# A change to a kernel

A Trainium2 kernel in raw Bass. Each change is traced through the code before it is run; then its result is given, and at the end why.

## The inputs

From the reference program:

~~~python
kernel_name = 'mk_adaln_d1_jaxref_r8_4675e3'
~~~

The reference program's inputs, by name, type and shape:

~~~text
L0_attn_x: float32 [16, 256, 128]
L0_attn_Wq: float32 [8, 128, 16]
L0_attn_bq: float32 [8, 16]
L0_attn_Wk: float32 [8, 128, 16]
L0_attn_bk: float32 [8, 16]
L0_attn_Wv: float32 [8, 128, 16]
L0_attn_bv: float32 [8, 16]
L0_attn_Wc2q: float32 [8, 16, 8]
L0_attn_bc2q: float32 [8, 8]
L0_attn_Wo: float32 [128, 128]
L0_attn_bo: float32 [128]
L0_attn_g1: float32 [128]
L0_attn_beta1: float32 [128]
L0_attn_g2: float32 [128]
L0_attn_beta2: float32 [128]
L0_attn_W1: float32 [128, 512]
L0_attn_b1: float32 [512]
L0_attn_Wm: float32 [512, 8]
L0_attn_bm: float32 [8]
L0_attn_Wqo: float32 [8, 512]
L0_attn_bqo: float32 [512]
L0_attn_W2: float32 [512, 128]
L0_attn_b2: float32 [128]
L0_ffn_W_exp: float32 [128, 512]
L0_ffn_b_exp: float32 [512]
L0_ffn_up_weights: float32 [9, 256, 2, 2]
L0_ffn_up_bias: float32 [512]
L0_ffn_down_weights: float32 [9, 256, 2, 2]
L0_ffn_W_con: float32 [512, 128]
L0_ffn_b_con: float32 [128]
L0_ffn_down_bias: float32 [128]
L0_c: float32 [16, 128]
L0_wmod: float32 [128, 768]
~~~

## The kernel

This version passes the check below. Parts that the changes do not touch are left out, as marked.

~~~python
from contextlib import ExitStack
import concourse.bass as bass
from concourse import mybir
F32 = mybir.dt.float32
F16 = mybir.dt.float16
ALU = mybir.AluOpType
ACT = mybir.ActivationFunctionType
AX = mybir.AxisListType
P = 128
B, S, D = 16, 256, 128
H, HD, NQ = 8, 16, 8
FF = 512
PB = 2
PAIRS = B // PB
TOK = PB * S
T = TOK // P
CH = FF // P
STAGES = 9
BLOCK_STAGES = 7
# ... lines 20 to 43 left out
LAST = {
# ... lines 45 to 47 left out
    "act": "T_f2 T_f3 P_e1/1 P_at/0 P_at/1 P_x1/0 P_x1/1 P_sin/0 P_sin/1 P_tanh/1 P_tanh/0 P_qe/0 "
           "P_qe/1 T_z/0 T_z/1 T_f0/0 T_f0/1 T_f1/0 T_f1/1 T_f2/0 T_f2/1 T_f3/0 T_f3/1",
    "dve": "P_o0/0 P_o1/1 P_u/0 P_u/1 P_x1/0 P_x1/1 T_out P_qm/0 P_rr/0 P_qm/1 P_rr/1 P_tanh/0 "
# ... lines 51 to 57 stand in the diff
A_sum A_agg A_var A_rstd A_xh A_tp h_ready A_qkmm A_qk1 A_qk2 A_n2 A_qk3 A_rn A_qn A_qmm q_ready A_kmm k_ready
A_vmm v_ready A_hi A_lo A_tq A_tk qf_ready kf_ready
fid_mm sin_done tile_read cw_mm exp_done av_done o_ready
P_tO P_rec P_at P_tat P_atF P_umm P_s1 P_g1 P_v1 P_r1 P_xh1 P_tx1 P_x1F P_qmm P_qm P_rr P_sin P_tanh P_qe
# ... lines 62 to 71 stand in the diff
        eng.wait_ge(sem, count)
def build(nc, a, out):
    ctx = ExitStack()
    with ctx:
        def sb(name, shape, dt=F32):
            return ctx.enter_context(nc.sbuf_tensor(name, shape, dt))
        def pb(name, shape, dt=F32):
            return ctx.enter_context(nc.psum_tensor(name, shape, dt))
        s = {name: ctx.enter_context(nc.semaphore(name)) for name in SEMS}
        ident = sb("ident", [P, P])
# ... lines 82 to 89 left out
        wup = sb("wup", [P, FF])
        wdn = sb("wdn", [P, CH, P])
        cols = sb("cols", [P, 14])
        bup = sb("bup", [P, CH])
# ... lines 94 to 98 left out
        BQ, BK, BV, BO, G1, BETA1, B1, UPB = 0, 1, 2, 3, 4, 5, 6, 10
# ... lines 100 to 103 left out
        rows = [sb(f"rows{i}", [P, PB, 4, D]) for i in range(2)]
# ... lines 105 to 135 left out
        sines = sb("sines", [P, 2, 1024])
# ... lines 137 to 139 left out
        at_T = sb("at_T", [P, T, D])
        at_F = sb("at_F", [P, TOK])
        xh1 = sb("xh1", [P, T, D])
        x1_F = sb("x1_F", [P, TOK])
# ... lines 144 to 150 left out
        vv = sb("vv", [P, T, D])
        xB = sb("xB", [P, T, D])
        x2 = sb("x2", [P, T, D])
        x2c = sb("x2c", [P, T, D])
        z = sb("z", [P, T, D])
        h2_F = sb("h2_F", [P, TOK])
        g_F = sb("g_F", [P, CH, TOK])
        o_T = sb("o_T", [P, T, D])
        score = [pb(f"score{i}", [P, 1024]) for i in range(2)]
        av = pb("av", [P, 512])
        ca_ = pb("chainA", [P, 512])
        cp_ = pb("chainP", [P, 512])
# ... lines 163 to 185 stand in the diff
        bcast1 = xh1[:, 3, :]
        sT = x2[:, 0, 0:B]
        wqT = x2[:, 1, :]
        wkT = x2[:, 2, :]
        blk = x2[:, 3, 0:64]
        bc2q_row = x2[:, 3, 64:128]
        wm = x2c[:, 0, 0:CH * NQ].rearrange("p (c q) -> p c q", c=CH)
# ... lines 193 to 200 left out
        vec16 = vv[0:B, :, :]
        b1_cols = o_T[:, :, :]
        one = sb("one", [1, 1])
# ... lines 204 to 206 left out
        head_mask = sb("head_mask", [P, H])
        wc2q = sb("wc2q", [P, NQ])
# ... lines 209 to 218 stand in the diff
        def batches(h):
            return range(PB) if h is None else range(h, h + 1)
        def tile_slice(h):
            return slice(0, T) if h is None else slice(2 * h, 2 * h + 2)
        def batch_slice(h):
            return slice(0, PB) if h is None else slice(h, h + 1)
# ... lines 225 to 245 left out
        def last_step(chain_p, chain_t, step):
            if "/" not in step:
                chain_t(step, PAIRS - 2, 0)
            else:
                step, h = step.split("/")
# ... lines 251 to 269 stand in the diff
            with eng.If(unmet > 0):
                with eng.Fori(0, PAIRS // 2) as i:
# ... lines 272 to 276 left out
        def _(sp):
            def load(dst, src, sem="w_first"):
                sp.dma_start(dst, src).then_inc(s[sem], 16)
            def rest(dst, src):
                load(dst, src, "w_rest")
            def x_load(dst, sem, n, at):
                sp.dma_start(dst[:, :, :], x_d[at]).then_inc(s[sem], 16)
# ... lines 284 to 291 left out
            at = 0
# ... lines 293 to 299 left out
            load(wc2q[:, :], a["L0_attn_Wc2q"].rearrange("h d q -> (h d) q"))
            load(bc2q_row, a["L0_attn_bc2q"].rearrange("h q -> (h q)").partition_broadcast(P))
            load(wv[:, :].rearrange("f (h d) -> f h d", h=H), a["L0_attn_Wv"].rearrange("h f d -> f h d"))
            for j, name in enumerate(("L0_attn_g2", "L0_attn_beta2", "L0_ffn_b_con", "L0_ffn_down_bias")):
                rest(vec16[:, j, :], a[name].partition_broadcast(B))
            rest(w1, a["L0_attn_W1"])
            rest(wm, a["L0_attn_Wm"].rearrange("(c k) q -> k c q", c=CH))
# ... lines 307 to 332 stand in the diff
                mod_in(n, base)
            def mod_in(n, base=0):
                need(sp, s["h_ready"], n)
                sp.dma_start(modA[:, :, :], mod_cols[:, bass.ds(PB * (n - base), PB), 0:3]).then_inc(s["modA_in"], 16)
            def prev_in(n, q, base=0):
                need(sp, s["P_xB"], n)
                x_load(x_p, "xp_in", n, n - base)
# ... lines 340 to 343 left out
            def modP_in(n, base=0):
                need(sp, s["T_h2"], n)
                sp.dma_start(modP[:, :, :], mod_cols[:, bass.ds(PB * (n - base), PB), 3:5]).then_inc(s["modP_in"], 16)
            def queries_out(n, q):
                sp.wait_ge(s["q_ready"], n + 1)
                for h in range(H):
                    at = 32 * (h % 4)
                    sp.dma_start(q_R[q][at:at + HD, h // 4, :], q_F[q][HD * h:HD * h + HD, :])\
                      .then_inc(s["qR_in"], 16)
            def keys_out(n, q):
                sp.wait_ge(s["k_ready"], n + 1)
                for h in range(H):
                    at = 32 * (h % 4)
                    sp.dma_start(k_R[q][at:at + HD, h // 4, :], k_F[HD * h:HD * h + HD, :])\
                      .then_inc(s["kR_in"], 16)
            def store(n, base=0):
                sp.wait_ge(s["T_out"], n + 1)
                sp.dma_start(out_d[n - base], o_T[:, :, :]).then_inc(s["stored"], 16)
            def body(n, q, prev, last, nxt):
                for step in PLAN["sp"].split():
# ... lines 364 to 370 left out
                        prev_in(n, q)
                    elif step == "queries" and nxt:
# ... lines 373 to 406 stand in the diff
                body(2 * i + 2, 0, True, True, True)
                body(2 * i + 3, 1, True, True, True)
# ... lines 409 to 412 left out
            for h in range(PB):
                sp.wait_ge(*due("T_out", PAIRS, h))
                sp.dma_start(out_d[PAIRS - 1][:, tile_slice(h), :], o_T[:, tile_slice(h), :])\
                  .then_inc(s["stored"] if h else s["L_stored"], 16)
            sp.wait_ge(s["L_stored"], 16)
            sp.wait_ge(s["stored"], 16 * (PAIRS + 1))
# ... lines 419 to 425 left out
            general_pass(sp, general, lambda: sp.wait_ge(s["stored"], 16 * (2 * PAIRS + 1)))
        @block.tensor
        def _(pe):
            mm = nc.tensor.matmul
            def transposes(bank, tiles, eye=ident, first=0):
                for t, tile in enumerate(tiles, first):
                    last = nc.tensor.transpose(bank[:, P * t:P * t + P], tile, eye[:, :])
                return last
            def first_products():
                pe.wait_ge(s["w_ident"], 4)
                pe.wait_ge(s["pr_silu"], 1)
                nc.tensor.transpose(cp_[:, 0:B], c_silu, ident[0:B, 0:B]).then_inc(s["pr_mm"], 1)
                chain_a("A_h", 0, 0)
                pe.wait_ge(s["pr_ev"], 1)
# ... lines 440 to 444 left out
                last.then_inc(s["pr_mm"], 1)
                pe.wait_ge(s["w_first"], 16 * FIRST_LOADS)
                transposes(cx_, [wq[:, :], wk[:, :]])
                nc.tensor.transpose(av[:, 0:14], vec_rows, ident[0:14, 0:14]).then_inc(s["pr_mm"], 1)
                pe.wait_ge(s["pr_ev"], 3)
                mm(score[0][:, 512:513], wo[:, :], cols[:, BV:BV + 1], start=True, stop=True)\
                        .then_inc(s["pr_mm"], 1)
                pe.wait_ge(s["pr_ev"], 5)
                mm(score[0][:, 0:64], wqT, blk, start=True, stop=True)
                mm(score[0][:, 64:128], wkT, blk, start=True, stop=True)
                mm(score[0][:, 128:192], bcasts, blk, start=True, stop=True)
                mm(score[0][:, 192:256], bcast1, blk, start=True, stop=True).then_inc(s["pr_mm"], 1)
            def rest_transposes():
                pe.wait_ge(s["w_rest"], 16 * REST_LOADS)
                transposes(cx_, [w1[:, P * c:P * c + P] for c in range(CH)]).then_inc(s["pr_mm"], 1)
                for c in range(CH):
# ... lines 461 to 469 stand in the diff
                    mm(av[:, 0:NQ], w1T[:, P * c:P * c + P], wm[:, c, :], start=c == 0, stop=c == CH - 1)
                for c in range(CH):
                    last = mm(av[:, NQ:2 * NQ], b1_cols[:, c, :], wm[:, c, :], start=c == 0, stop=c == CH - 1)
                last.then_inc(s["pr_mm"], 1)
                pe.wait_ge(s["pr_ev"], 8)
# ... lines 475 to 487 stand in the diff
                    need(pe, s["qf_ready"], n)
                    need(pe, s["T_g"], CH * (n - 2))
                    transposes(ca_, [xh[:, t, :] for t in range(T)]).then_inc(s["A_tp"], 1)
                elif step == "A_qk":
                    pe.wait_ge(s["h_ready"], n + 1)
                    if first(n):
                        pe.wait_ge(s["pr_ev"], 6)
# ... lines 495 to 497 left out
                elif step == "A_q":
                    pe.wait_ge(s["A_qk1"], n + 1)
                    mm(ca_[:, :], wq[:, :], h_F[q][:, :], start=True, stop=True).then_inc(s["A_qmm"], 1)
                elif step == "A_k":
                    pe.wait_ge(s["q_ready"], n + 1)
                    mm(ca_[:, :], wk[:, :], h_F[q][:, :], start=True, stop=True).then_inc(s["A_kmm"], 1)
# ... lines 504 to 508 left out
                elif step in ("A_tk", "A_tq"):
                    side = step == "A_tk"
                    pe.wait_ge(s["v_ready" if side else "kf_ready"], n + 1)
                    pe.wait_ge(s["A_lo"], 2 * n + 2 - side)
                    for g in range(2):
                        for t in range(T):
                            at = H * t + 4 * g
# ... lines 516 to 519 left out
            def chain_p(step, n, q, h=None):
                bank = bank_p(h)
# ... lines 522 to 569 left out
            def chain_t(step, n, q, h=None, alone=False):
                bank = bank_t(h)
# ... lines 572 to 597 left out
            def norm_rows(n, m):
# ... lines 599 to 603 left out
                for u in range(2):
                    for k in range(2):
                        c = H * (2 * (m // 4) + k) + 2 * (m % 4) + u
                        at = S * u + P * k
# ... lines 608 to 610 left out
            def shifts(n, q, m):
# ... lines 612 to 614 left out
                for u in range(2):
                    h = 2 * (m % 4) + u
                    for k in range(2):
                        at = 32 * (h % 4)
# ... lines 619 to 623 left out
            def cosines(n, q, m):
# ... lines 625 to 628 left out
                for k in range(2):
                    for u in range(2):
                        h = 2 * (m % 4) + u
                        at = 32 * (h % 4)
# ... lines 633 to 636 left out
            def dots(n, q, m, general=False):
# ... lines 638 to 644 left out
                for k in range(2):
                    for u in range(2):
                        h = 2 * (m % 4) + u
                        at = 512 * u + S * k
# ... lines 649 to 653 left out
                        else:
                            for i in range(2):
                                half = score[m % 2][:, at + P * i:at + P * i + P]
# ... lines 657 to 671 left out
            def body(n, q, prev, last, nxt, general=False):
# ... lines 673 to 685 left out
                for k in range(2 * TILES):
                    if k < TILES:
                        if general:
                            norm_rows(n, k)
                        cosines(n, q, k)
# ... lines 691 to 710 stand in the diff
                body(2 * i + 2, 0, True, True, True)
                body(2 * i + 3, 1, True, True, True)
            body(PAIRS - 2, 0, True, True, True)
            body(PAIRS - 1, 1, True, True, False)
            for step in LAST["pe"].split():
# ... lines 716 to 725 left out
            mm(av[0:1, 0:1], n_good[:, :], ones_col[:, :], start=True, stop=True).then_inc(s["flag_mm"], 1)
            general_pass(pe, general)
        @block.scalar
        def _(act):
            fn = nc.scalar.activation
            act.wait_ge(s["ones_ready"], 1)
            act.wait_ge(s["w_mod"], 16 * 2)
            fn(c_silu, c_sb, ACT.Silu).then_inc(s["pr_silu"], 1)
            def chain_a(step, n, q):
                if step == "A_h":
                    if first(n):
                        act.wait_ge(s["pr_mod"], 1)
# ... lines 738 to 741 left out
                    for b in range(PB):
                        src = ca_[:, S * b:S * b + S]
# ... lines 744 to 758 left out
                elif step in ("A_hk", "A_hq"):
                    side = int(step == "A_hk")
# ... lines 761 to 789 left out
            def chain_t(step, n, q, h=None, alone=False):
# ... lines 791 to 797 left out
                elif step != "T_out":
                    c = int(step[3])
                    act.wait_ge(*due("T_up", CH * n + c + 1, h, c + 1))
                    fn(g_F[:, c, toks(h)], bank_up(h, c, alone)[:, toks(h)], ACT.Gelu, bias=bup[:, c:c + 1])\
                        .then_inc(sem("T_g", h), 1)
            def body(n, q, prev, last, nxt, general=False):
# ... lines 804 to 817 left out
                for k in range(2 * TILES):
                    m = k % TILES
                    if k < TILES:
# ... lines 821 to 824 left out
                        need(act, s["tile_read"],
                             2 * TILES * n + m - 1 if m >= 2 else 2 * TILES * (n - 1) + m + TILES - 1)
                        fn(sines[:, m % 2, :], score[m % 2][:, :], ACT.Sin, scale=SIN_SCALE).then_inc(s["sin_done"], 1)
                    else:
# ... lines 829 to 834 stand in the diff
            body(1, 1, True, False, True)
            with act.Fori(0, (PAIRS - 4) // 2) as i:
# ... lines 837 to 840 left out
            for step in LAST["act"].split():
# ... lines 842 to 856 left out
        def _(dve):
# ... lines 858 to 868 left out
            def taken(n_mm):
                dve.wait_ge(s["pr_mm"], n_mm)
            def scalars():
                taken(1)
                v.tensor_copy(sT, cp_[:, 0:B]).then_inc(s["pr_ev"], 1)
# ... lines 874 to 878 left out
                v.tensor_copy(mod_cols[:, :, 1], score[1][:, B:2 * B]).then_inc(s["pr_ev"], 1)
                taken(3)
                v.tensor_copy(cols[:, :], av[:, 0:14]).then_inc(s["pr_ev"], 1)
                v.tensor_copy(x2[:, 1:3, :].rearrange("p a b -> p (a b)"), cx_[:, 0:256]).then_inc(s["pr_ev"], 1)
                dve.wait_ge(s["pr_ev"], 3)
# ... lines 884 to 886 left out
                v.tensor_tensor(blk.rearrange("p (h q) -> p h q", h=H), wc2q[:, :].unsqueeze(1).broadcast_to([P, H, NQ]),
                                head_mask[:, :].unsqueeze(2).broadcast_to([P, H, NQ]), ALU.mult)\
                    .then_inc(s["pr_ev"], 1)
                taken(4)
                v.tensor_tensor(rec[:, 0:1], score[0][:, 512:513], cols[:, BO:BO + 1], ALU.add).then_inc(s["pr_bo"], 1)
                dve.wait_ge(s["pr_bo"], 1)
                v.tensor_scalar(mod_cols[:, :, 2], mod_cols[:, :, 1], rec[:, 0:1], None, ALU.add)\
                        .then_inc(s["pr_mod"], 1)
                taken(5)
                v.tensor_copy(wqk[:, :], score[0][:, 0:P])
                v.tensor_tensor(bqk_row[:, :].rearrange("p (s c) -> p s c", s=2),
                                score[0][:, P:2 * P].rearrange("p (s c) -> p s c", s=2),
                                bc2q_row.unsqueeze(1).broadcast_to([P, 2, 64]), ALU.add).then_inc(s["pr_ev"], 1)
            def gates():
                dve.wait_ge(s["w_rest"], 16 * REST_LOADS)
                v.tensor_scalar(gate_s, gate, 0.0, 2.0, ALU.is_ge, ALU.mult)
                v.scalar_tensor_tensor(gate_rows[:, 0:2, :], gate, -1.0, gate, ALU.mult, ALU.max)
                v.tensor_tensor(vec16[:, 2, :], vec16[:, 2, :], vec16[:, 3, :], ALU.add).then_inc(s["pr_c"], 1)
                dve.wait_ge(s["pr_c"], 1)
                v.tensor_scalar(gate, gate_rows[:, 0:2, :], 0.25, None, ALU.max).then_inc(s["pr_c"], 1)
                dve.wait_ge(s["pr_c"], 2)
                v.scalar_tensor_tensor(gate_s, gate_s, -1.0, gate, ALU.add, ALU.mult).then_inc(s["pr_c"], 1)
                dve.wait_ge(s["pr_c"], 3)
                v.tensor_tensor(gate_rows[:, 0, :], gate_s[:, 0, :], vec16[:, 0, :], ALU.mult)
                v.tensor_tensor(gate_rows[:, 1, :], gate_s[:, 0, :], vec16[:, 1, :], ALU.mult)
                v.tensor_copy(gate_rows[:, 2, :], gate_s[:, 1, :])
                v.tensor_tensor(gate_rows[:, 3, :], gate_s[:, 1, :], vec16[:, 2, :], ALU.mult).then_inc(s["pr_rows"], 1)
            def rest_weights():
                for i in range(CH):
                    v.tensor_scalar(b1_cols[:, i, :], ident[:, :], 0.0, cols[:, B1 + i:B1 + i + 1], ALU.mult, ALU.add)
                taken(6)
# ... lines 918 to 954 stand in the diff
                for t in tiles_in(h):
                    last = v.bn_stats(stat[c][:, t, :], tiles[t])
# ... lines 957 to 962 left out
                v.tensor_tensor(mean, even, odd, ALU.add).then_inc(sem(sem_agg, h), 1)
                dve.wait_ge(*due(sem_agg, 3 * n + 1, h, 1))
                v.scalar_tensor_tensor(square, square, 0.25, square, ALU.mult, ALU.mult).then_inc(sem(sem_agg, h), 1)
                v.tensor_scalar(mean, mean, 0.5, None, ALU.mult).then_inc(sem(sem_agg, h), 1)
# ... lines 967 to 976 left out
            def chain_a(step, n, q):
# ... lines 978 to 984 left out
                elif step == "A_qk":
                    dve.wait_ge(s["A_qkmm"], n + 1)
                    need(dve, s["A_qn"], 2 * n)
                    v.tensor_tensor(qk[:, :, :, :], ca_[:, :].rearrange("p (t s c) -> p s t c", t=T, s=2),
                                    bqk_row[:, :].rearrange("p (s c) -> p s c", s=2).unsqueeze(2)
                                    .broadcast_to([P, 2, T, 64]), ALU.add).then_inc(s["A_qk1"], 1)
# ... lines 991 to 1001 left out
                elif step in ("A_lk", "A_lq"):
                    side = int(step == "A_lk")
# ... lines 1004 to 1014 left out
            def chain_p(step, n, q, h=None):
                bank, ts, bs, am = bank_p(h), tile_slice(h), batch_slice(h), amps(h)
# ... lines 1017 to 1108 left out
            def maxima(n, m):
# ... lines 1110 to 1116 left out
                v.tensor_scalar(top[:, :], shrink[:, 0:4], -1.0, None, ALU.mult).then_inc(s["G_neg"], 1)
            def body(n, q, prev, last, nxt, general=False):
# ... lines 1119 to 1129 left out
                if general:
                    v.tensor_tensor(norms[:, :], n2c[:, :], rn[:, :], ALU.mult).then_inc(s["G_norm"], 1)
                for k in range(2 * TILES):
# ... lines 1133 to 1137 left out
                    if k < TILES:
                        dve.wait_ge(s["sin_done"], TILES * n + m + 1)
                        need(dve, s["av_done"], 4 * n)
                        v.scalar_tensor_tensor(prob[:, m, :], sines[:, m % 2, :], 10.0, score[m % 2][:, :],
                                               ALU.add, ALU.mult).then_inc(s["tile_read"], 1)
                    else:
                        dve.wait_ge(s["cw_mm"], TILES * n + m + 1)
# ... lines 1145 to 1154 stand in the diff
                    scalars()
# ... lines 1156 to 1167 stand in the diff
                body(2 * i + 2, 0, True, True, True)
                body(2 * i + 3, 1, True, True, True)
            body(PAIRS - 2, 0, True, True, True)
            body(PAIRS - 1, 1, True, True, False)
            for step in LAST["dve"].split():
# ... lines 1173 to 1185 left out
            v.tensor_reduce(n_good[:, :], good[:, :], AX.X, ALU.add).then_inc(s["flag_sum"], 1)
            dve.wait_ge(s["flag_mm"], 1)
            v.tensor_scalar(flag[:, :], av[0:1, 0:1], 96.0 * P - 0.5, None, ALU.is_lt).then_inc(s["flag_ready"], 1)
            general_pass(dve, general)
        @block.gpsimd
        def _(pool):
            g = nc.gpsimd
            g.memset(ident[:, :], 0.0).then_inc(s["w_ident"], 1)
# ... lines 1194 to 1197 left out
            for eye in (ident, ident16):
                g.affine_select(out=eye[:, :], in_=eye[:, :], compare_op=ALU.not_equal, fill=1.0,
                                base=0, pattern=[[-1, P]], channel_multiplier=1).then_inc(s["w_ident"], 1)
            g.affine_select(out=head_mask[:, :], in_=head_mask[:, :], compare_op=ALU.is_ge, fill=0.0,
                            base=0, pattern=[[-HD, H]], channel_multiplier=1).then_inc(s["w_ident"], 1)
            pool.wait_ge(s["w_ident"], 6)
# ... lines 1204 to 1215 stand in the diff
                if step == "A_stats":
                    pool.wait_ge(s["A_var"], n + 1)
                    power(rstd["A"][:, :], var["A"][:, :], s["A_rstd"])
                elif step == "A_n2":
                    pool.wait_ge(s["A_qk3"], n + 1)
                    for side in (1, 0):
                        half = slice(32 * side, 32 * side + 32)
                        power(rn[:, half], n2c[:, half], s["A_rn"])
                        pool.wait_ge(s["A_rn"], 2 * n + 2 - side)
# ... lines 1225 to 1255 left out
            def body(n, q, prev, last, nxt, general=False):
# ... lines 1257 to 1264 left out
                        elif step[0] == "A" and nxt:
                            chain_a(step, n + 1, 1 - q)
# ... lines 1267 to 1283 stand in the diff
                body(2 * i + 2, 0, True, True, True)
                body(2 * i + 3, 1, True, True, True)
            body(PAIRS - 2, 0, True, True, True)
            body(PAIRS - 1, 1, True, True, False)
            for step in LAST["pool"].split():
# ... lines 1289 to 1317 left out
~~~

## The check

Each version is built for the chip and then run in the instruction-level simulator with its race detector on. The run must end, and the outputs must be finite and agree with the reference within bounds. A version can fail by a data race, a semaphore race, a deadlock, NaN or inf, wrong values, a read of memory that it has not written, or a refusal by the build. The simulator fills memory that was never written with NaN and refuses most reads of bytes that still belong to an earlier tile.

## Change 1, to the kernel above

~~~diff
--- before.py
+++ after.py
@@ -51,7 +51,7 @@
            "P_tanh/1 P_y/0 P_v/0 P_y/1 P_x2/0 P_v/1 P_x2/1 P_z/0 P_z/1 T_out/0 T_out/1",
     "pool": "P_o0/0 P_u/0 P_o1/1 P_u/1 P_y/0 P_y/1 P_x2/0 P_x2/1 P_z/0 P_z/1",
 }
-STAGE_SLOTS = "0 2 4 5 8 9 11"
+FOLD_SLOTS = "0 1 2 3 4 5 6 7"
 SEMS = """
 w_mod w_first w_rest w_zero w_ident w_mask ones_ready
 x_in modA_in modP_in xp_in rows_in kR_in qR_in stored
@@ -62,10 +62,10 @@
 P_tqe P_qeF P_ymm P_s2 P_g2 P_v2 P_r2d P_v P_vG P_xB P_x2 P_x2c P_s3 P_g3 P_v3 P_r3d P_z
 T_z T_h2 T_up T_g T_y T_yG T_out
 G_norm G_row G_shrink G_scaled G_done G_dots G_max G_neg flag_good flag_sum flag_mm flag_ready
-pr_c pr_silu pr_mm pr_ev pr_bo pr_mod pr_rows pr_done pr_pe
+pr_c pr_silu pr_mm pr_ev pr_bo pr_mod pr_rows pr_done
 LP_tat LP_atF LP_umm LP_sum LP_agg LP_var LP_rstd LP_xh1 LP_tx1 LP_x1F LP_qmm LP_qm LP_rr LP_sin LP_tanh LP_qe
 LP_tqe LP_qeF LP_ymm LP_v LP_xB LP_x2 LP_x2c LP_z L_stored LT_z LT_h2 LT_up LT_g LT_y LT_out
-b_row up_in0 up_in1 up_in2 dn_in0 dn_in1 bf_up bf_b bf_dn
+w_fold f_eye f_mats f_cols f_cross f_diag f_up f_y f_dn f_z f_bias f_mu f_md
 """.split()
 def need(eng, sem, count):
     if not isinstance(count, int) or count > 0:
@@ -163,23 +163,28 @@
         cx_ = pb("chainX", [P, 512])
         ca16 = ca_[:, :].bitcast(F16)
         rows_dram = nc.dram_tensor("gate_rows", [B, 4 * D], F32, kind="Internal").ap()
-        ring = sb("ring", [P, 3, 1024])
-        up_w = [ring[:, i, :] for i in range(3)]
-        dn_w = [g_F[:, 2 * i:2 * i + 2, :].rearrange("p a b -> p (a b)") for i in range(2)]
+        up_rows = sb("up_rows", [BLOCK_STAGES * CH, 2 * P])
+        dn_rows = sb("dn_rows", [BLOCK_STAGES * CH, 2 * P])
+        cross_rows = sb("cross_rows", [8, 4 * P])
+        pair_eye = sb("pair_eye", [P, P // 2])
+        up_cols = sb("up_cols", [P, 2, BLOCK_STAGES * CH])
+        dn_cols = sb("dn_cols", [P, 2, BLOCK_STAGES * CH])
+        cross_cols = sb("cross_cols", [P, 4, 2, 2, 2])
+        crossings = sb("crossings", [P, 2, CH * CH])
+        up_mats = [sb(f"up_mats{i}", [P, CH, P]) for i in range(2)]
+        dn_mats = [sb(f"dn_mats{i}", [P, CH, P]) for i in range(2)]
+        up_diag = sb("up_diag", [P, CH * CH, P])
+        dn_diag = g_F[:, :, :].rearrange("p c (a i) -> p (c a) i", i=P)
+        y_up = sb("y_up", [P, CH, P + 1])
+        z_dn = sb("z_dn", [P, CH, P])
+        wcon = sb("wcon", [P, CH * D])[:, :]
+        bias_parts = sb("bias_parts", [P, CH, CH])
+        bias_sum = sb("bias_sum", [P, CH])
         wmod = prob[:, 0, 0:6 * D]
         w1 = o_F[:, 0, :]
         w1T = o_F[:, 1, :]
-        wcon = sines[:, 0, 0:512]
-        wcon_t = x2[:, :, :].rearrange("p t d -> p (t d)")
         w2 = sines[:, 1, 0:512]
-        prod_up = h2_F[:, :], at_T[:, :, :].rearrange("p t d -> p (t d)")
         b_blocks = at_F[0:CH, 0:P]
-        bexp = x1_F[0:1, :]
-        b_w = [rows[1][0:CH, :, :, :].rearrange("p b r (h w) -> p (b r h w)", h=1).rearrange("p (j w) -> p j w", j=4),
-               sb("b_w", [CH, BLOCK_STAGES - 4, 2 * P])[:, :, :]]
-        prod_blocks = [sb(f"prod_blocks{i}", [CH, P]) for i in range(2)]
-        prod_dn = z[:, :, :].rearrange("p t d -> p (t d)"), xh1[:, :, :].rearrange("p t d -> p (t d)")
-        prod_b = [o_T[0:1, :, :].rearrange("p t d -> p (t d)"), vv[0:1, :, :].rearrange("p t d -> p (t d)")]
         c_sb = xh1[0:B, 0, :]
         c_silu = xh1[0:B, 1, :]
         bcasts = xh1[:, 2, :]
@@ -209,10 +214,8 @@
         x_d = a["L0_attn_x"].rearrange("b s d -> (b s) d").rearrange("(n t p) d -> n p t d", t=T, p=P)
         out_d = out.rearrange("b s d -> (b s) d").rearrange("(n t p) d -> n p t d", t=T, p=P)
         block = ctx.enter_context(nc.Block())
-        FIRST_LOADS, REST_LOADS = 14, 16
-        EARLY_STAGES = 3
-        *slots, FOLDED_AT = [int(k) for k in STAGE_SLOTS.split()]
-        STAGE_AT = {k: EARLY_STAGES + i for i, k in enumerate(slots)}
+        FIRST_LOADS, REST_LOADS, FOLD_LOADS = 14, 11, 7
+        FOLD_AT = {int(k): i for i, k in enumerate(FOLD_SLOTS.split())}
         FIRST = 0
         def tiles_in(h):
             return range(T) if h is None else range(2 * h, 2 * h + 2)
@@ -251,19 +254,26 @@
                 (chain_t if step[0] == "T" else chain_p)(step, PAIRS - 1, 1, int(h))
         def first(n):
             return isinstance(n, int) and n == FIRST
-        def pairs_of(x, st):
-            return x.rearrange("p (n c j) -> p n c j", c=2, j=st)
-        def products(op, y, w, prods, transposed, stage, step):
-            st = 2 ** stage
-            how = "p (n j c r) -> p r n c j" if transposed else "p (n j r c) -> p r n c j"
-            wv_ = w[0:y.shape[0], :].rearrange(how, j=st, r=2, c=2)
-            for r in range(2):
-                op.tensor_tensor(pairs_of(prods[r], st), pairs_of(y, st), wv_[:, r], ALU.mult).then_inc(step, 1)
-        def sums(op, y, prods, stage, step):
-            st = 2 ** stage
-            for r in range(2):
-                pv = pairs_of(prods[r], st)
-                op.tensor_tensor(pairs_of(y, st)[:, :, r, :], pv[:, :, 0, :], pv[:, :, 1, :], ALU.add).then_inc(step, 1)
+        def stage_mats_of(op, mats, cols_of, stage, up, made):
+            wide = [P, CH, 2, P // 2]
+            column = cols_of[:, :, CH * stage:CH * stage + CH]
+            if stage == (BLOCK_STAGES - 1 if up else 0):
+                how = "p b (v k) -> p b v k" if up else "p b (k v) -> p b k v"
+                eye, col = pair_eye[:, :].unsqueeze(1), column.rearrange("p v b -> p b v")
+                eye, col = (eye.unsqueeze(1), col.unsqueeze(3)) if up else (eye.unsqueeze(3), col.unsqueeze(2))
+                if not up:
+                    wide = [P, CH, P // 2, 2]
+                op.tensor_tensor(mats[:, :, :].rearrange(how, v=2), eye.broadcast_to(wide), col.broadcast_to(wide),
+                                 ALU.mult).then_inc(made, 1)
+                return
+            st = 2 ** (stage if up else stage - 1)
+            wide = [P, CH, P // (4 * st), st]
+            places = mats[:, :, :].rearrange("p b (a n v j) -> p a v b n j", a=2, v=2, j=st)
+            eyes = pair_eye[:, :].rearrange("p (n a j) -> p a n j", a=2, j=st)
+            for i in range(4):
+                last = op.tensor_tensor(places[:, i // 2, i % 2], eyes[:, i // 2].unsqueeze(1).broadcast_to(wide),
+                                        column[:, i % 2].unsqueeze(2).unsqueeze(3).broadcast_to(wide), ALU.mult)
+            last.then_inc(made, 1)
         def general_pass(eng, pair, after=None):
             eng.wait_ge(s["flag_ready"], 1)
             unmet = eng.value_load(flag[0:1, 0:1], min_val=0, max_val=1)
@@ -307,26 +317,16 @@
             rest(wqo[0:NQ, :], a["L0_attn_Wqo"])
             rest(wqo[NQ:NQ + 1, :], a["L0_attn_bqo"].rearrange("(a n) -> a n", a=1))
             rest(w2.rearrange("k (c f) -> k c f", c=CH), a["L0_attn_W2"].rearrange("(c k) f -> k c f", c=CH))
-            rest(wcon.rearrange("k (c f) -> k c f", c=CH), a["L0_ffn_W_con"].rearrange("(c k) f -> k c f", c=CH))
-            rest(wup[:, :], a["L0_ffn_W_exp"])
-            rest(b_blocks, a["L0_ffn_b_exp"].rearrange("(c n) -> c n", c=CH))
-            for tile, stages_ in ((b_w[0], slice(0, 4)), (b_w[1], slice(4, BLOCK_STAGES))):
-                rest(tile, a["L0_ffn_up_weights"][stages_].rearrange("j (c k) r i -> c j (k r i)", c=CH))
             rest(bm_row, a["L0_attn_bm"].partition_broadcast(P))
             sp.wait_ge(s["w_zero"], 1)
             rest(b2_rows[NQ:NQ + 1, :], a["L0_attn_b2"].rearrange("(a n) -> a n", a=1))
-            def up_in(j):
-                if j >= 3:
-                    sp.wait_ge(s["bf_up"], 4 * (j - 2))
-                    need(sp, s["bf_b"], 4 * (j - 2) if j - 3 >= BLOCK_STAGES else 0)
-                sp.dma_start(up_w[j % 3], a["L0_ffn_up_weights"][j].rearrange("k r c -> (k r c)").partition_broadcast(P))\
-                  .then_inc(s[f"up_in{j % 3}"], 16)
-            def dn_in(j):
-                if j >= 2:
-                    sp.wait_ge(s["bf_dn"], 4 * (j - 1))
-                src = a["L0_ffn_down_weights"][STAGES - 1 - j]
-                sp.dma_start(dn_w[j % 2], src.rearrange("k r c -> (k r c)").partition_broadcast(P))\
-                  .then_inc(s[f"dn_in{j % 2}"], 16)
+            for side, (tile, name) in enumerate(((up_rows, "L0_ffn_up_weights"), (dn_rows, "L0_ffn_down_weights"))):
+                load(tile[:, :], a[name][0:BLOCK_STAGES].rearrange("j (b k) r c -> (j b) (k r c)", b=CH), "w_fold")
+                load(cross_rows[4 * side:4 * side + 4, :],
+                     a[name][BLOCK_STAGES:STAGES].rearrange("j (n i) r c -> (j n) (i r c)", n=2), "w_fold")
+            load(wup[:, :], a["L0_ffn_W_exp"], "w_fold")
+            load(b_blocks, a["L0_ffn_b_exp"].rearrange("(c n) -> c n", c=CH), "w_fold")
+            load(wcon.rearrange("k (c f) -> k c f", c=CH), a["L0_ffn_W_con"].rearrange("(c k) f -> k c f", c=CH), "w_fold")
             def next_in(n, base=0):
                 need(sp, s["A_xh"], n)
                 x_load(x_a, "x_in", n, n - base)
@@ -373,34 +373,16 @@
                         queries_out(n + 1, 1 - q)
                     elif step == "keys" and nxt:
                         keys_out(n + 1, 1 - q)
-            up_in(0)
-            dn_in(0)
-            sp.wait_ge(s["pr_mod"], 1)
-            for j in (1, 2):
-                up_in(j)
-            dn_in(1)
             queries_out(0, 0)
             keys_out(0, 0)
+            sp.wait_ge(s["pr_mod"], 1)
             next_in(1)
             sp.wait_ge(s["pr_rows"], 1)
             sp.dma_start(rows_dram, gate_rows.rearrange("b r d -> b (r d)")).then_inc(s["stored"], 16)
-            up_in(3)
-            dn_in(2)
             sp.wait_ge(s["stored"], 16)
             prev_in(0, 0)
-            up_in(4)
-            dn_in(3)
-            for j in (5, 6, 7):
-                dn_in(j - 1)
-                up_in(j)
             queries_out(1, 1)
             keys_out(1, 1)
-            dn_in(7)
-            up_in(8)
-            sp.wait_ge(s["bf_b"], 4 * BLOCK_STAGES)
-            for c in range(CH):
-                sp.dma_start(bexp[:, P * c:P * c + P], b_blocks[c:c + 1, :]).then_inc(s["b_row"], 16)
-            dn_in(8)
             sp.wait_ge(s["pr_done"], 1)
             body(1, 1, True, False, True)
             with sp.Fori(0, (PAIRS - 4) // 2) as i:
@@ -461,9 +443,6 @@
                     last = nc.tensor.transpose(cp_[:, (NQ + 1) * c:(NQ + 1) * (c + 1)], wqo[:, P * c:P * c + P],
                                                ident[0:NQ + 1, 0:NQ + 1])
                 last.then_inc(s["pr_mm"], 1)
-                pe.wait_ge(s["pr_bo"], 1)
-                transposes(score[0][:, 512:1024], [wcon[:, P * c:P * c + P] for c in range(CH)])\
-                    .then_inc(s["pr_mm"], 1)
             def rest_products():
                 pe.wait_ge(s["pr_ev"], 7)
                 for c in range(CH):
@@ -475,13 +454,59 @@
                 for c in range(CH):
                     last = mm(score[1][0:NQ + 1, 0:D], wqoT[:, c, :], w2[:, D * c:D * c + D], start=c == 0, stop=c == CH - 1)
                 last.then_inc(s["pr_mm"], 1)
-            def folded():
-                pe.wait_ge(s["bf_dn"], 4 * STAGES)
-                transposes(cx_, [wcon_t[:, P * c:P * c + P] for c in range(CH)]).then_inc(s["pr_pe"], 1)
-                pe.wait_ge(s["bf_b"], 4 * STAGES)
+            def fold_columns():
+                pe.wait_ge(s["w_fold"], 16 * FOLD_LOADS)
+                rows_n = BLOCK_STAGES * CH
+                for base, tile, up in ((0, up_rows, True), (2 * rows_n, dn_rows, False)):
+                    for r in range(2):
+                        for c in range(2):
+                            half, at = (c, r) if up else (r, c)
+                            mm(cx_[64 * half:64 * half + 64, base + rows_n * at:base + rows_n * (at + 1)],
+                               tile[:, :].rearrange("p (k w) -> p w k", w=4)[:, 2 * r + c],
+                               ident[0:rows_n, 0:rows_n], start=True, stop=True)
+                for i in range(4):
+                    nc.tensor.transpose(cx_[:, 256 + 8 * i:264 + 8 * i],
+                                        cross_rows[:, :].rearrange("p (i w) -> p w i", w=4)[:, i], ident[0:8, 0:8])
+                for half in range(2):
+                    last = mm(cx_[64 * half:64 * half + 64, 288:288 + CH],
+                              b_blocks.rearrange("c (k w) -> c w k", w=2)[:, half], ident[0:CH, 0:CH], start=True, stop=True)
+                last.then_inc(s["f_cols"], 1)
+                pe.wait_ge(s["pr_bo"], 1)
                 for c in range(CH):
-                    last = mm(cp_[:, 128 + c:129 + c], bexp[:, P * c:P * c + P], one[:, :], start=True, stop=True)
-                last.then_inc(s["pr_pe"], 1)
+                    for half in range(2):
+                        last = mm(score[0][64 * half:64 * half + 64, 512 + P * c:512 + P * c + P],
+                                  wup[:, P * c:P * c + P].rearrange("p (k w) -> p w k", w=2)[:, half], ident[:, :],
+                                  start=True, stop=True)
+                last.then_inc(s["f_cols"], 1)
+            def fold(i):
+                if i < BLOCK_STAGES:
+                    pe.wait_ge(s["f_mu"], i + 1)
+                    pe.wait_ge(s["f_y"], 2 + i)
+                    for c in range(CH):
+                        last = mm((cp_, cx_)[c // 2][:, (P + 1) * (c % 2):(P + 1) * (c % 2 + 1)],
+                                  up_mats[i % 2][:, c, :], y_up[:, c, :], start=True, stop=True)
+                    last.then_inc(s["f_up"], 1)
+                else:
+                    pe.wait_ge(s["f_diag"], 2)
+                    pe.wait_ge(s["f_y"], 2 + i)
+                    for r in range(CH):
+                        for c in range(CH):
+                            last = mm(cp_[:, P * r:P * r + P], y_up[:, c, 0:P], up_diag[:, CH * r + c, :],
+                                      start=c == 0, stop=c == CH - 1)
+                    last.then_inc(s["f_up"], 1)
+                if i == 0:
+                    pe.wait_ge(s["f_diag"], 1)
+                    for c in range(CH):
+                        for r in range(CH):
+                            last = mm(av[:, P * c:P * c + P], dn_diag[:, CH * r + c, :], wcon[:, P * r:P * r + P],
+                                      start=r == 0, stop=r == CH - 1)
+                else:
+                    pe.wait_ge(s["f_md"], i)
+                    pe.wait_ge(s["f_z"], i)
+                    for c in range(CH):
+                        last = mm(av[:, P * c:P * c + P], dn_mats[(i - 1) % 2][:, c, :],
+                                  z_dn[:, c, :], start=True, stop=True)
+                last.then_inc(s["f_dn"], 1)
             def chain_a(step, n, q):
                 if step == "A_h":
                     pe.wait_ge(s["A_xh"], n + 1)
@@ -691,20 +716,21 @@
                     else:
                         dots(n, q, k - TILES, general)
                     steps(k + 1)
-                    if first(n) and k == FOLDED_AT:
-                        folded()
+                    if first(n) and k in FOLD_AT:
+                        fold(FOLD_AT[k])
                 if first(n):
                     pe.wait_ge(s["pr_done"], 1)
-                    pe.wait_ge(s["bf_up"], 4 * STAGES)
+                    pe.wait_ge(s["f_z"], BLOCK_STAGES + 1)
             first_products()
             for step in A_STEPS:
                 if step == "A_q":
                     rest_transposes()
                 if step == "A_tk":
                     rest_products()
+                    fold_columns()
                 if step != "A_h":
                     chain_a(step, 0, 0)
-            pe.wait_ge(s["pr_ev"], 10)
+            pe.wait_ge(s["pr_ev"], 9)
             body(FIRST, 0, False, False, True)
             body(1, 1, True, False, True)
             with pe.Fori(0, (PAIRS - 4) // 2) as i:
@@ -829,6 +855,11 @@
                         act.wait_ge(s["tile_read"], 2 * TILES * n + TILES + m + 1)
                         fn(prob[:, m, :], prob[:, m, :], ACT.Exp, scale=0.05).then_inc(s["exp_done"], 1)
                     steps(k + 1)
+                    if first(n) and k in FOLD_AT:
+                        i = FOLD_AT[k]
+                        act.wait_ge(s["f_dn"], i + 1)
+                        folded = wdn if i == BLOCK_STAGES else z_dn
+                        fn(folded[:, :, :].rearrange("p c d -> p (c d)"), av[:, :], ACT.Copy).then_inc(s["f_z"], 1)
             for step in A_STEPS:
                 chain_a(step, 0, 0)
             body(FIRST, 0, False, False, True)
@@ -918,37 +949,55 @@
                 v.tensor_copy(w1T, cx_[:, :]).then_inc(s["pr_ev"], 1)
                 taken(7)
                 v.tensor_copy(wqoT.rearrange("p c q -> p (c q)"), cp_[:, 0:CH * (NQ + 1)]).then_inc(s["pr_ev"], 1)
+            def products_out():
                 taken(8)
-                v.tensor_copy(wcon_t, score[0][:, 512:1024]).then_inc(s["pr_ev"], 1)
-            def products_out():
-                taken(9)
                 v.tensor_copy(wfm[:, :], av[:, 0:NQ])
                 v.tensor_tensor(bfm_row[:, :], av[:, NQ:2 * NQ], bm_row, ALU.add)
-                taken(10)
+                taken(9)
                 dve.wait_ge(s["w_rest"], 16 * REST_LOADS)
                 v.tensor_tensor(wq2[:, :], score[1][0:NQ + 1, 0:D], b2_rows, ALU.add).then_inc(s["pr_ev"], 1)
-                dve.wait_ge(s["pr_ev"], 10)
-            def stage(j):
-                dve.wait_ge(s[f"dn_in{j % 2}"], 16 * (j // 2 + 1))
-                products(v, wcon_t, dn_w[j % 2], prod_dn, True, STAGES - 1 - j, s["bf_dn"])
-                if j < BLOCK_STAGES:
-                    b, b_prods, w = b_blocks, [x[:, :] for x in prod_blocks], b_w[j // 4][:, j % 4, :]
-                else:
-                    b, b_prods, w = bexp, prod_b, up_w[j % 3]
-                    dve.wait_ge(s[f"up_in{j % 3}"], 16 * (j // 3 + 1))
-                    dve.wait_ge(s["b_row"], 16 * CH)
-                products(v, b, w, b_prods, False, j, s["bf_b"])
-                dve.wait_ge(s["bf_dn"], 4 * j + 2)
-                sums(v, wcon_t, prod_dn, STAGES - 1 - j, s["bf_dn"])
-                dve.wait_ge(s["bf_b"], 4 * j + 2)
-                sums(v, b, b_prods, j, s["bf_b"])
-                dve.wait_ge(s["bf_dn"], 4 * j + 4)
-                dve.wait_ge(s["bf_b"], 4 * j + 4)
-            def folded():
-                dve.wait_ge(s["pr_pe"], 2)
-                v.tensor_copy(wdn[:, :, :].rearrange("p c d -> p (c d)"), cx_[:, :])
-                v.tensor_tensor(bup[:, :], cp_[:, 128:128 + CH], cols[:, UPB:UPB + CH], ALU.add)\
-                        .then_inc(s["pr_done"], 1)
+            def fold_columns():
+                dve.wait_ge(s["f_cols"], 1)
+                wide = 2 * BLOCK_STAGES * CH
+                for side, cols_of in enumerate((up_cols, dn_cols)):
+                    v.tensor_copy(cols_of[:, :, :].rearrange("p v w -> p (v w)"), cx_[:, wide * side:wide * side + wide])\
+                        .then_inc(s["f_mats"], 1)
+                v.tensor_copy(cross_cols[:, :, :, :, :].rearrange("p w s j n -> p (w s j n)"), cx_[:, 256:288])\
+                    .then_inc(s["f_cross"], 1)
+                v.tensor_copy(y_up[:, :, P], cx_[:, 288:288 + CH]).then_inc(s["f_y"], 1)
+                dve.wait_ge(s["f_cols"], 2)
+                v.tensor_copy(y_up[:, :, 0:P], score[0][:, 512:1024].rearrange("p (c f) -> p c f", c=CH))\
+                    .then_inc(s["f_y"], 1)
+                dve.wait_ge(s["f_cross"], 1)
+                for side in range(2):
+                    eighth = cross_cols[:, :, side, 1, :].rearrange("p (r c) n -> p r n c", c=2)
+                    seventh = cross_cols[:, :, side, 0, :].rearrange("p (r c) n -> p r n c", c=2)
+                    for r in range(2):
+                        out_ = crossings[:, side, 8 * r:8 * r + 8].rearrange("p (q c d) -> p q c d", q=2, c=2)
+                        v.tensor_tensor(out_, eighth[:, r].unsqueeze(3).broadcast_to([P, 2, 2, 2]),
+                                        seventh, ALU.mult).then_inc(s["f_cross"], 1)
+            def fold_diagonals():
+                dve.wait_ge(s["f_cross"], 5)
+                for side, diag in ((1, dn_diag), (0, up_diag[:, :, :])):
+                    v.tensor_tensor(diag, ident[:, :].unsqueeze(1).broadcast_to([P, CH * CH, P]),
+                                    crossings[:, side, :].unsqueeze(2).broadcast_to([P, CH * CH, P]), ALU.mult)\
+                        .then_inc(s["f_diag"], 1)
+            def fold(i):
+                dve.wait_ge(s["f_up"], i + 1)
+                if i < BLOCK_STAGES:
+                    for half in range(2):
+                        last = v.tensor_copy(y_up[:, 2 * half:2 * half + 2, :].rearrange("p c f -> p (c f)"),
+                                             (cp_, cx_)[half][:, 0:2 * (P + 1)])
+                    last.then_inc(s["f_y"], 1)
+                    return
+                dve.wait_ge(s["f_y"], 2 + i)
+                v.tensor_tensor(bias_parts[:, :, :], crossings[:, 0, :].rearrange("p (r c) -> p r c", c=CH),
+                                y_up[:, :, P].unsqueeze(1).broadcast_to([P, CH, CH]), ALU.mult).then_inc(s["f_bias"], 1)
+                v.tensor_copy(wup[:, :], cp_[:, :])
+                dve.wait_ge(s["f_bias"], 1)
+                v.tensor_reduce(bias_sum[:, :], bias_parts[:, :, :], AX.X, ALU.add).then_inc(s["f_bias"], 1)
+                dve.wait_ge(s["f_bias"], 2)
+                v.tensor_tensor(bup[:, :], bias_sum[:, :], cols[:, UPB:UPB + CH], ALU.add).then_inc(s["pr_done"], 1)
                 v.memset(spare[:, :], 1.0).then_inc(s["T_yG"], 1)
             def stats(c, n, tiles, sem_sum, sem_agg, sem_var, h=None):
                 ts = tile_slice(h)
@@ -1145,10 +1194,8 @@
                         v.scalar_tensor_tensor(prob[:, m, :], score[m % 2][:, :], 2.5, prob[:, m, :],
                                                ALU.mult, ALU.add).then_inc(s["tile_read"], 1)
                     steps(k + 1)
-                    if first(n) and k in STAGE_AT:
-                        stage(STAGE_AT[k])
-                    if first(n) and k == FOLDED_AT:
-                        folded()
+                    if first(n) and k in FOLD_AT:
+                        fold(FOLD_AT[k])
             for step in A_STEPS:
                 chain_a(step, 0, 0)
                 if step == "A_norm":
@@ -1156,12 +1203,10 @@
                 if step == "A_n2":
                     rest_weights()
                     gates()
-                    dve.wait_ge(s["pr_rows"], 1)
-                    stage(0)
                     products_out()
-                    stage(1)
-                if step == "A_tq":
-                    stage(2)
+                    fold_columns()
+                if step == "A_tk":
+                    fold_diagonals()
             body(FIRST, 0, False, False, True)
             body(1, 1, True, False, True)
             with dve.Fori(0, (PAIRS - 4) // 2) as i:
@@ -1204,12 +1249,15 @@
             g.affine_select(out=head_mask[:, :], in_=head_mask[:, :], compare_op=ALU.is_ge, fill=0.0,
                             base=HD - 1, pattern=[[HD, H]], channel_multiplier=-1).then_inc(s["w_mask"], 1)
             g.memset(b2_rows, 0.0).then_inc(s["w_zero"], 1)
-            def stage(j):
-                pool.wait_ge(s[f"up_in{j % 3}"], 16 * (j // 3 + 1))
-                products(g, wup[:, :], up_w[j % 3], prod_up, False, j, s["bf_up"])
-                pool.wait_ge(s["bf_up"], 4 * j + 2)
-                sums(g, wup[:, :], prod_up, j, s["bf_up"])
-                pool.wait_ge(s["bf_up"], 4 * j + 4)
+            def stage_mats(i):
+                if i == 0:
+                    pool.wait_ge(s["f_mats"], 2)
+                if i >= 2:
+                    pool.wait_ge(s["f_up"], i - 1)
+                stage_mats_of(g, up_mats[i % 2], up_cols, i, True, s["f_mu"])
+                if i >= 2:
+                    pool.wait_ge(s["f_dn"], i)
+                stage_mats_of(g, dn_mats[i % 2], dn_cols, BLOCK_STAGES - 1 - i, False, s["f_md"])
             def power(out_, in_, sem):
                 g.tensor_tensor(out_, in_, neg_half[:, 0:in_.shape[1]], ALU.pow).then_inc(sem, 1)
             def chain_a(step, n, q):
@@ -1267,17 +1315,16 @@
                 steps(0)
                 for k in range(2 * TILES):
                     steps(k + 1)
-                    if first(n) and k in STAGE_AT:
-                        stage(STAGE_AT[k])
+                    if first(n) and k in FOLD_AT and 2 <= FOLD_AT[k] + 2 < BLOCK_STAGES:
+                        stage_mats(FOLD_AT[k] + 2)
+            g.tensor_tensor(pair_eye[:, :], ident[:, 0:P // 2], ident[:, P // 2:P], ALU.add).then_inc(s["f_eye"], 1)
+            pool.wait_ge(s["f_eye"], 1)
             pool.wait_ge(s["w_zero"], 1)
             for step in A_STEPS:
                 chain_a(step, 0, 0)
-                if step == "A_stats":
-                    pool.wait_ge(s["w_rest"], 16 * REST_LOADS)
-                    stage(0)
                 if step == "A_tq":
-                    for j in range(1, EARLY_STAGES):
-                        stage(j)
+                    for i in range(2):
+                        stage_mats(i)
             body(FIRST, 0, False, False, True)
             body(1, 1, True, False, True)
             with pool.Fori(0, (PAIRS - 4) // 2) as i:
~~~

### Trace

1. The hunks, in order.
- `STAGE_SLOTS` becomes `FOLD_SLOTS` (0 to 7). Ten semaphores leave (`pr_pe`, `b_row`, `up_in*`, `dn_in*`, `bf_*`) and thirteen arrive (`w_fold`, `f_*`).
- Buffers: `ring`, the second `b_w` tile and `prod_blocks` leave. `up_rows`, `dn_rows`, `cross_rows`, `pair_eye`, the column tiles, `up_mats`, `dn_mats`, `up_diag`, `y_up`, `z_dn`, `wcon` and the bias tiles arrive; `dn_diag` aliases `g_F`.
- `REST_LOADS` 16 to 11, `FOLD_LOADS` 7.
- `products`/`sums` become `stage_mats_of`.
- SP: seven `w_fold` loads; streamed stage loads removed.
- PE: `fold_columns` and `fold` on `cx_`, `cp_`, `av`, `score[0]`; pre-body wait `pr_ev` 10 to 9.
- ACT: copies `av` to `z_dn` or `wdn`.
- DVE: `fold_columns`, `fold_diagonals`, `fold`; waits on `pr_rows` and `pr_ev` 10 removed.
- Pool: `pair_eye`, `stage_mats`.

2. Load counts. The removed `rest` calls are `wcon`, `wup`, `b_blocks` and two `b_w` tiles: 16 - 5 = 11. The `w_fold` loads are 2 per side plus 3, so 7, and PE waits for 112, the full total. `pr_mm` loses one increment, so `taken(8)` and `taken(9)` match; `pr_ev` loses the `wcon_t` copy, so `wq2` is number 9. Counts agree.

3. Space. New bytes per partition: 1024+1024+2048+256+224+224+128+128+4096+4096+8192+2064+2048+2048+64+16 = 27,680. Removed: 12,288 + 3,072 + 1,024 = 16,384. Growth is 11,296 bytes. Other allocations are left out, so the total cannot be formed; this remains a risk. The semaphore growth is three.

4. Shapes in PE `fold_columns`. `up_rows` is [28, 256], viewed with w=4 as [28, 64]; with `ident[0:28, 0:28]` the output is [64, 28] at partition 0 or 64, a legal column tile start. Columns are 0..55 for up and 56..111 for down, as DVE copies with `wide` = 56. Cross transposes fill 256..287 in order (w, s, j, n), and bias fills 288..291. All lie in one bank, and every read column is written on all 128 partitions.

5. Does the partition permutation hold for up? Column values sit at partition 64c+k. Initially `y_up` has element 2k+w at 64w+k, matching stage 0. Stage s outputs n·2st + r·st + j; the next stage wants it at 64(n%2) + (n//2)·2st + r·st + j. This is `(a n v j)` with eye `(n a j)`. For stage 0, n has 32 values; for stage 5, st=32 and n=1; stage 6 uses natural `(v k)`. The four `places` writes cover all 128 columns.

6. Down. Columns sit at 64r+k with v=c, and stage 6 takes natural input. With st=2^(stage-1), output goes to 64a + n·2st + v·st + j, the input layout of the next lower stage. Stage 0 ends as `(k v)`, element 2k+c. The crossing order puts stages 8 and 7 first, as the old transposed loop did.

7. Are the crossings right? Stage 8 gives block 2r+q from 2c+q; stage 7 gives block 2c+q from 2c+d. The coefficient is eighth[r,q,c]·seventh[q,c,d], stored at 8r+4q+2c+d = 4(2r+q)+(2c+d). Up uses `CH * r + c`, summed over c. Down fold 0 sums over r with the same index, the transpose. Fold 7 gives [d, i], the layout of `wup`. The bias column follows with `bias_parts` reduced over c. Algebra closes.

8. `f_y` and `f_up`. DVE `fold_columns` raises `f_y` to 2. PE fold i waits `2 + i`: 2 at i=0, 5 at i=3, 9 at i=7, after seven DVE folds. DVE waits `f_up` i+1 before overwriting `y_up` and reading `cp_`/`cx_`, so PE has finished; the next PE write waits for the copy. At i=7 DVE waits `f_y` 9 before reading the bias column. No bank overlap follows.

9. Double buffers. Pool `stage_mats(i)` waits `f_up` i-1, the completion of fold i-2, before reusing `up_mats[i%2]`. `dn_mats[i%2]` was last read by fold i-1, and the wait is `f_dn` i. PE waits `f_mu` i+1 and `f_md` i. In the body Pool makes 2..6 at k=0..4; 0 and 1 are made before. Seven sets, all needed ones present.

10. Can Pool's wait form a cycle? At k=0 Pool makes up set 2 after `f_up` 1, then waits `f_dn` 2, from PE fold 1 at k=1. Fold 1 needs early sets 0 and 1, `f_z` 1 and `f_y` 3, from ACT and DVE at k=0. At k=3 Pool needs PE at k=4, whose up set 4 was made at k=2 and down set 3 at k=1. The fold waits alone are acyclic. PE must, however, pass `steps(k + 2)` while Pool stands after `steps(k + 1)`; the plan lines are left out, so a cycle through an A step cannot be excluded.

11. Is `score[0]` reused too early? DVE increments `pr_ev` to 9 in `products_out`, before `fold_columns` reads `score[0][:, 512:1024]`. PE then waits only `pr_ev` 9 before body 0, whose first cosines write `score[0]`. However PE also passes `pe.wait_ge(s["A_lo"], 2 * n + 2 - side)` in A_tk and A_tq. The increments of `A_lo` appear to belong to DVE's A_lk/A_lq, following A_n2; their lines are left out. The Trainium skill's PSUM page gives VectorE a strict FIFO queue, so an increment from that later DVE work would cover the copy. Closed on that reading.

12. `av`. Its prologue reads finish by `pr_ev` 9. Folds use k=0..7; dots begin at k=8. ACT copies fold 7 before its k=8 exponentials, and the attention products take `prob` after Exp, so they should follow the copy, though the dots lines are partly hidden. `wdn` is covered by PE's wait for `f_z` 8 at the end.

13. Aliases. `dn_diag` is read only in fold 0, and gelu writes to `g_F` start with the T chain, which body 0 lacks. `b_blocks` in `at_F` is read before P_atF work. Raw `wup` is read before `f_cols` 2, which DVE waits for long before overwriting it; later PE use is behind `pr_done`.

14. Engine legality and same-engine reads. Pool touches only SBUF; DVE and ACT read PSUM fp32. `pair_eye` waits on `f_eye`, crossings on `f_cross` 1 and 5 (1 + 4 increments), bias on `f_bias` 1 then 2. Patterns have at most three free dimensions. The removed `pr_rows` wait protected the removed stage scratch; SP keeps its own before storing the rows.

15. SP. `queries_out(0, 0)` before the `pr_mod` wait needs `q_ready`, downstream of that anyway. `prev_in(0, 0)` now starts sooner, after `stored` 16; aliases of `x_p` are left out, with no printed conflict.

16. Weighing. No printed line fails. The riskiest new access is PE's cosine write into `score[0]` after the DVE copy, closed by `pe.wait_ge(s["A_lo"], ...)` with DVE order. Residual risks are space, a hidden plan cycle and hidden aliases. The forecast is that it passes.

Verdict before the run: it passes the check (chance of passing: 77 in 100).

### Result

The version passed the check. It also gave the right result on a Trainium2 chip.

## Why change 1 passed

A near version failed with a data race:

~~~text
PsumBankConflict: PSUM bank conflict (core 0): DVE READ(av) and the earlier PE WRITE(av) both use PSUM bank 4, partitions 0-31, and nothing orders them: the earlier instruction is PE instruction #55 and engine DVE is only synchronized with PE instructions through #45.
Prior Instruction I-560 :  PE Matmult out=[dt.float32@av_set+92:[[512, 64], [1, 28]]] in=[dt.float32@ident_set:[[128, 28], [1, 28]], dt.float32@dn_rows_set+1:[[256, 28], [4, 64]]] start_tensor_calc=True stop_tensor_calc=True tile_size=(32, 64) tile_position=(0, 0) 
Current Instruction I-4518 : DVE TensorCopy wait:S[pr_mm]>=8 out=[dt.float32@wfm_set:[[8, 128], [1, 8]]] in=[dt.float32@av_set:[[512, 128], [1, 8]]] 
~~~

From that version to this one:

~~~diff
--- before.py
+++ after.py
@@ -458,16 +458,16 @@
                 pe.wait_ge(s["w_fold"], 16 * FOLD_LOADS)
                 rows_n = BLOCK_STAGES * CH
-                for bank, tile, up in ((cp_, up_rows, True), (av, dn_rows, False)):
+                for base, tile, up in ((0, up_rows, True), (2 * rows_n, dn_rows, False)):
                     for r in range(2):
                         for c in range(2):
                             half, at = (c, r) if up else (r, c)
-                            mm(bank[64 * half:64 * half + 64, 64 + rows_n * at:64 + rows_n * (at + 1)],
+                            mm(cx_[64 * half:64 * half + 64, base + rows_n * at:base + rows_n * (at + 1)],
                                tile[:, :].rearrange("p (k w) -> p w k", w=4)[:, 2 * r + c],
                                ident[0:rows_n, 0:rows_n], start=True, stop=True)
                 for i in range(4):
-                    nc.tensor.transpose(score[1][:, 256 + 8 * i:264 + 8 * i],
+                    nc.tensor.transpose(cx_[:, 256 + 8 * i:264 + 8 * i],
                                         cross_rows[:, :].rearrange("p (i w) -> p w i", w=4)[:, i], ident[0:8, 0:8])
                 for half in range(2):
-                    last = mm(score[1][64 * half:64 * half + 64, 288:288 + CH],
+                    last = mm(cx_[64 * half:64 * half + 64, 288:288 + CH],
                               b_blocks.rearrange("c (k w) -> c w k", w=2)[:, half], ident[0:CH, 0:CH], start=True, stop=True)
                 last.then_inc(s["f_cols"], 1)
@@ -959,10 +959,11 @@
             def fold_columns():
                 dve.wait_ge(s["f_cols"], 1)
-                for bank, cols_of in ((cp_, up_cols), (av, dn_cols)):
-                    v.tensor_copy(cols_of[:, :, :].rearrange("p v w -> p (v w)"), bank[:, 64:64 + 2 * BLOCK_STAGES * CH])\
+                wide = 2 * BLOCK_STAGES * CH
+                for side, cols_of in enumerate((up_cols, dn_cols)):
+                    v.tensor_copy(cols_of[:, :, :].rearrange("p v w -> p (v w)"), cx_[:, wide * side:wide * side + wide])\
                         .then_inc(s["f_mats"], 1)
-                v.tensor_copy(cross_cols[:, :, :, :, :].rearrange("p w s j n -> p (w s j n)"), score[1][:, 256:288])\
+                v.tensor_copy(cross_cols[:, :, :, :, :].rearrange("p w s j n -> p (w s j n)"), cx_[:, 256:288])\
                     .then_inc(s["f_cross"], 1)
-                v.tensor_copy(y_up[:, :, P], score[1][:, 288:288 + CH]).then_inc(s["f_y"], 1)
+                v.tensor_copy(y_up[:, :, P], cx_[:, 288:288 + CH]).then_inc(s["f_y"], 1)
                 dve.wait_ge(s["f_cols"], 2)
                 v.tensor_copy(y_up[:, :, 0:P], score[0][:, 512:1024].rearrange("p (c f) -> p c f", c=CH))\
~~~

The easiest place to break is the PSUM bank that PE `fold_columns` writes. It runs straight after `rest_products`, whose last results DVE may not have read yet. The change writes the fold columns to `cx_`. The last printed DVE reader of `cx_` before that write is `v.tensor_copy(w1T, cx_[:, :]).then_inc(s["pr_ev"], 1)`, the seventh `pr_ev` increment. PE has passed `pe.wait_ge(s["pr_ev"], 7)` at the head of `rest_products`, so that read is complete. The `score[0]` part has its own guard, `pe.wait_ge(s["pr_bo"], 1)`.

The near version wrote the down columns with `(av, dn_rows, False)`. DVE `v.tensor_copy(wfm[:, :], av[:, 0:NQ])` waits only for `pr_mm` 8. No PE wait follows that read before the new write. The message names exactly this pair, I-560 on `dn_rows` and I-4518. The columns are disjoint, 92 onward against 0 to 7, but the bank is the same. Its `score[1]` transposes likely met the `wq2` read in the same way (not run). Its `cp_` writes were covered by the `pr_ev` 8 wait.

The rule comes from the message and the Trainium skill's PSUM page: two engines on one bank and quadrant must be ordered, whatever the columns.

The trace in hindsight. The forecast was right. The deciding place was passed over, however. Step 4 checks shapes and "All lie in one bank" but never asks which DVE read of `cx_` precedes the PE write; `pr_ev` 7 closes that. Step 12's "Its prologue reads finish by `pr_ev` 9" holds for the folds because PE waits for 9 before the body; the near version wrote `av` before that wait. Step 2's `pr_ev` recount supplied the numbers but did not apply them. Steps 10, 11, 12 and 15 rested on left-out lines, and step 14's reason for the removed `pr_rows` wait is a guess. The result settles the doubts on space, a plan cycle and hidden aliases for this version.

To carry over. When setup products move to another PSUM bank, list the last reader of every bank the matmuls now write. Find the wait on PE that covers that reader before the first write, even where the columns are disjoint.
